# A change to a kernel

A Trainium2 kernel in raw Bass. Each change is traced through the code before it is run; then its result is given, and at the end why.

## The inputs

The reference program's inputs, by name, type and shape:

~~~text
L0_attn_x: float32 [4, 512, 256]
L0_attn_W_K: float32 [16, 128, 256]
L0_attn_W_Q: float32 [16, 128, 256]
L0_attn_W_V: float32 [16, 128, 256]
L0_attn_W_O: float32 [256, 2048]
L0_ffn_down_w: float32 [256, 128]
L0_ffn_down_b: float32 [128]
L0_ffn_up_w: float32 [128, 256]
L0_ffn_up_b: float32 [256]
L0_ffn_router_w: float32 [256, 8]
L0_ffn_router_b: float32 [8]
L0_ffn_shared_w1: float32 [128, 128]
L0_ffn_shared_b1: float32 [128]
L0_ffn_shared_w2: float32 [128, 128]
L0_ffn_shared_b2: float32 [128]
L0_ffn_core_w: float32 [256, 256]
L0_ffn_core_b: float32 [256]
L0_ffn_e0_w1: float32 [128, 128]
L0_ffn_e0_b1: float32 [128]
L0_ffn_e0_w2: float32 [128, 128]
L0_ffn_e0_b2: float32 [128]
L0_ffn_e1_w1: float32 [128, 256]
L0_ffn_e1_b1: float32 [256]
L0_ffn_e1_w2: float32 [256, 128]
L0_ffn_e1_b2: float32 [128]
L0_ffn_e2_w1: float32 [128, 384]
L0_ffn_e2_b1: float32 [384]
L0_ffn_e2_w2: float32 [384, 128]
L0_ffn_e2_b2: float32 [128]
L0_ffn_e3_w1: float32 [128, 512]
L0_ffn_e3_b1: float32 [512]
L0_ffn_e3_w2: float32 [512, 128]
L0_ffn_e3_b2: float32 [128]
L0_ffn_e4_w1: float32 [128, 128]
L0_ffn_e4_b1: float32 [128]
L0_ffn_e4_w2: float32 [128, 128]
L0_ffn_e4_b2: float32 [128]
L0_ffn_e5_w1: float32 [128, 256]
L0_ffn_e5_b1: float32 [256]
L0_ffn_e5_w2: float32 [256, 128]
L0_ffn_e5_b2: float32 [128]
L0_ffn_e6_w1: float32 [128, 384]
L0_ffn_e6_b1: float32 [384]
L0_ffn_e6_w2: float32 [384, 128]
L0_ffn_e6_b2: float32 [128]
L0_ffn_e7_w1: float32 [128, 512]
L0_ffn_e7_b1: float32 [512]
L0_ffn_e7_w2: float32 [512, 128]
L0_ffn_e7_b2: float32 [128]
L0_c: float32 [4, 256]
L0_wmod: float32 [256, 1536]
~~~

## The kernel

This version passes the check below. Parts that the changes do not touch are left out, as marked.

~~~python
from contextlib import ExitStack
import concourse.bass as bass
from concourse import mybir
F32 = mybir.dt.float32
F32R = mybir.dt.float32r
U32 = mybir.dt.uint32
ALU = mybir.AluOpType
ACT = mybir.ActivationFunctionType
AX = mybir.AxisListType
B, S, D, H, DH = 4, 512, 256, 16, 128
NU = B * H
NG = 4
HID = [128, 256, 384, 512, 128, 256, 384, 512]
NC = sum(HID) // 128
ORDER = [3, 2, 0, 1, 4, 5, 6, 7]
PLACE = [n for n, e in enumerate(ORDER) for _ in range(HID[e] // 128)]
LAG = 3
EULER = 2.718281828459045
WARM = 60, 16, 12
INV = 1.0 / float(DH) ** 0.5
BIG = 3.0e38
F_W1, F_DOWN, F_CORE, F_SH1, F_SH2, F_UP, F_RT = 0, 2560, 2816, 3328, 3456, 3584, 3840
F_END = 3856
W2_END = NC * 128
C_ID, C_MASK, C_EXM, C_IOTA, C_COST, C_RB, C_ONE, C_END = 0, 128, 640, 800, 808, 816, 824, 832
B_DOWN, B_SH1, B_B1, B_SH2, B_END = 0, 1, 2, 22, 23
P_OFF = [0, 128, 384, 768]
S_AT = [(1, 0), (2, 256), (1, 128), (0, 0)]
S_ORDER = [(1, [0, 2]), (0, [3]), (2, [1])]
T_BLK = [(0, 4), (4, 3), (8, 2), (7, 1)]
def unit(u):
    return u // 16, (u % 16) // 4, u % 4
def attention_plan():
    pre, post = {}, {}
    fill = {}
    def put(where, i, *events):
        where.setdefault(i, []).extend(events)
    put(post, 0, ("ms",))
    for b in (1, 2, 3):
        i = (0, 2, 5)[b - 1]
        if b == 1:
            put(pre, i, ("h", b, 0))
            put(post, i, ("h", b, 1))
            continue
        fill[i] = [[("st", b, 0)], [("st", b, 1)], [("st", b, 2)], [("st", b, 3)]]
        fill[i + 1] = [[("nm", b, 0)], [("nm", b, 1)]]
        put(post, i + 1, ("h", b, 0))
        put(post, i + 2, ("h", b, 1))
    for n in range(4, 16):
        put(pre, 16 * (n // 4 - 1) + 5 + 2 * (n % 4), ("wh", n))
    for n in range(16, 20):
        put(pre, 34 + n, ("wh", n))
    for b in range(2):
        fill[54 + 4 * b] = [[("st", B + b, k)] for k in range(4)]
        fill[55 + 4 * b] = [[("nm", B + b, 0)], [("nm", B + b, 1)]]
        put(post, 55 + 4 * b, ("h2", b, 0))
        put(post, 56 + 4 * b, ("h2", b, 1))
    put(post, 57, ("r", 0))
    fill[58] = [[("rs", 0, 1), ("rs", 0, 2)]] + fill[58]
    put(post, 58, *[("rp", 0, c) for c in range(4)])
    fill[59] += [[], [("rs", 0, 3)], [("rs", 0, 4)]]
    fill[60] = [[("rs", 0, k)] for k in range(5, 10)]
    fill[61] = [[("rs", 0, 10)], [("rs", 0, 11)]]
    put(post, 60, ("wh", 20))
    plan = [("mod0",)] + [("st", 0, k) for k in range(4)] + [
        ("silu",), ("nb", 0), ("nm", 0, 0), ("nm", 0, 1), ("mod",), ("wh", 0), ("ld", 2),
        ("h", 0, 0), ("h", 0, 1), ("wh", 1), ("ld", 3),
        ("q", 0), ("st", 1, 0), ("st", 1, 1), ("k", 0), ("wh", 2), ("ld", 4), ("S", 0), ("st", 1, 2), ("st", 1, 3),
        ("q", 1), ("ri", 0), ("k", 1), ("norm", 0), ("nb", 1), ("ty", 0), ("nm", 1, 0), ("nm", 1, 1), ("v", 0, 0),
        ("mg",), ("tr", 0), ("S", 1), ("q", 2), ("ri", 1), ("k", 2), ("norm", 1), ("ty", 1), ("pt", 0), ("mh",), ("v", 0, 1),
        ("wh", 3), ("tr", 1)]
    loads = {0: [5]}
    for i, events in pre.items():
        for ev in events:
            if ev[0] == "wh":
                loads.setdefault(i + 1, []).append(ev[1] + 2)
    for i in range(NU - 2):
        steps = list(fill.get(i, []))
        def add(*events):
            for ev in events:
                plan.append(ev)
                if steps and ev[0] in ("S", "q", "wo", "z", "v"):
                    plan.extend(steps.pop(0))
        if i + 2 < NU:
            add(("S", i + 2))
        if i + 3 < NU:
            add(("q", i + 3))
        if i + 2 < NU:
            add(("ri", i + 2))
        if i + 3 < NU:
            add(("k", i + 3))
        if i + 2 < NU:
            add(("norm", i + 2))
        if i >= 2:
            add(("wo", i // 2 - 1, i % 2))
        if i + 2 < NU:
            add(("ty", i + 2), ("v", i // 2 + 1, i % 2))
        if i + 1 < NU:
            add(("pt", i + 1))
        add(*pre.get(i, []))
        add(("z", i))
        if i + 2 < NU:
            add(("tr", i + 2))
        plan += [("ld", n) for n in loads.get(i, [])]
        plan += [ev for group in steps for ev in group]
        plan += post.get(i, [])
    plan += [("dn", 0), ("b1",)] + [("rs", 0, k) for k in range(12, 15)]
    return plan + [("r", 1), ("pt", NU - 1), ("z", NU - 2), ("ld", 22)]
def ffn_plan():
    last = NU // 2 - 1
    at = {}
    def put(t, j, *events):
        at.setdefault((t, j), []).extend(events)
    put(0, 0, ("st", 6, 0), ("st", 6, 1), ("wt", 0), ("wo", last - 1, 0))
    put(0, 1, ("st", 6, 2), ("st", 6, 3), ("wo", last - 1, 1), ("wh", 21))
    put(0, 2, ("wl", 0), ("nm", 6, 0), ("nm", 6, 1), ("z", NU - 1))
    put(0, 3, ("rs", 1, 1), ("rs", 1, 2))
    put(0, 4, ("h2", 2, 0), ("wh", 22))
    put(0, 5, ("wo", last, 0), ("d0", 0))
    put(0, 6, ("wo", last, 1), ("wl", 1), ("d0", 1))
    put(0, 7, ("h2", 2, 1), ("wl", 2), ("wl", 3), ("d0", 2))
    for k, j in enumerate((8, 9, 10, 10)):
        put(0, j, ("st", 7, k))
    for c in range(3):
        put(0, 9 + c, ("dta", c))
    put(0, 12, ("dt",), ("nm", 7, 0))
    put(0, 14, ("nm", 7, 1))
    put(0, 16, ("h2", 3, 0))
    put(0, 19, ("hs", 0, 0))
    put(0, 18, ("h2", 3, 1))
    put(0, 13, ("dn", 1))
    put(1, 1, ("gx", 0, 0), ("hs", 0, 1))
    put(1, 3, ("gx", 0, 1))
    put(1, 6, ("D", 0))
    for b, n in ((1, 5), (2, 26), (3, 47)):
        def at_(i, *events):
            put(*divmod(i, NC + 1), *events)
        if b > 1:
            at_(n, ("r", b))
            at_(n + 1, ("rs", b, 1), ("rs", b, 2))
        for c in range(4):
            at_(n + c if b == 1 else n + 2 + 2 * c, ("rp", b, c))
        for k in range(3, 10):
            at_(n + 10 - 4 * (b == 1) + (k - 3) // 3, ("rs", b, k))
        for k in range(10, 15):
            at_(n + 14 - 4 * (b == 1) + (k - 10) // 3, ("rs", b, k))
        at_(n + 17 - 5 * (b == 1), ("wt", b))
    for t in range(1, B):
        put(t, 2, ("xb", t - 1))
        put(t, 3, ("D", t))
        put(t, 6, ("o", t - 1), ("hs", t, 0))
        put(t, 8, ("gx", t, 0), ("hs", t, 1), ("up", t - 1, 0))
        put(t, 10, ("gx", t, 1), ("up", t - 1, 1))
        if t + 1 < B:
            put(t, 17, ("dn", t + 1))
    put(B - 1, 18, ("xb", B - 1))
    chunks = B * (NC + 1)
    plan, later = [], []
    for n in range(chunks + LAG):
        if n < chunks:
            plan.append(("w1", n))
        if n >= LAG:
            plan.append(("w2", n - LAG))
        plan += at.get(divmod(n, NC + 1), [])
        if n >= LAG and EXP_OF(n - LAG) != EXP_OF(n - LAG + 1):
            t, e = EXP_OF(n - LAG)
            plan.append(("acc", t, e))
            if e and 8 * t + e + 3 < 8 * B:
                later.append(8 * t + e + 3)
        while later and (later[0] < 8 or ("wt", later[0] // 8) in plan):
            plan.append(("wl", later.pop(0)))
    plan += [("o", B - 1), ("up", B - 1, 0), ("up", B - 1, 1)]
    return plan
def EXP_OF(n):
    t, j = divmod(n, NC + 1)
    return t, (0 if j == 0 else 1 + PLACE[j - 1])
MISC = {"h": True, "q": True, "k": True, "v": True, "z": True, "wo": False, "h2": True, "r": False,
        "dn": True, "up": False, "wt": False, "D": False, "mg": False, "ms": False, "dt": False}
BY_V = (0, 1, 21, 22)
ACT_NM = ((0, 1), (1, 0), (1, 1))
OWN = [("acc", B - 1, 8)]
def build(nc, x, ct, wmod, wat, wfa, wfb, cst, bcol, b2, ub, cb, out, scr, scw):
    attention = attention_plan()
    plan = attention + ffn_plan()
    use, rd, last_of, bank_no, used_before = {}, {}, {}, {}, {}
    for n, ev in enumerate(plan):
        if ev[0] in MISC:
# ... lines 188 to 201 left out
    with ExitStack() as ctx:
        def sb(name, cols, dt=F32, parts=128):
            return ctx.enter_context(nc.sbuf_tensor(name, [parts, cols], dt))
        def sem(name):
            return ctx.enter_context(nc.semaphore(name))
        hh, hl = sb("hh", 4096, F32R), sb("hl", 4096, F32R)
        W = [sb("W0", 8192, F32R), sb("W1", 8192, F32R)]
        X = sb("X", 4096)
        tmp = sb("tmp", 1024)
        fb = sb("fb", 1024)
        stage = sb("stage", 2048)
        cc = sb("cc", C_END)
        gab = sb("gab", 1024 + 1280)
# ... lines 215 to 220 left out
        rs = sb("rs", 16)
        sm = sb("sm", 4)
        nb = sb("nb", 4)
        ri = sb("ri", 4)
# ... lines 225 to 232 left out
        with ExitStack() as att:
            def sa(name, cols, dt=F32):
                return att.enter_context(nc.sbuf_tensor(name, [128, cols], dt))
            qk = sa("qk", 2048, F32R)
            PB = sa("PB", 1280)
# ... lines 238 to 249 left out
        PS = [ctx.enter_context(nc.psum_tensor(f"S{n}", [128, 512], F32)) for n in range(3)]
        PT = [ctx.enter_context(nc.psum_tensor(f"T{n}", [128, 512], F32)) for n in range(2)]
        M = [ctx.enter_context(nc.psum_tensor(f"M{n}", [128, 512], F32)) for n in range(3)]
        ident = cc[:, C_ID:C_ID + 128]
        Yt = gab[:, 1024:2304]
        mask = cc[:, C_MASK:C_MASK + 512]
        s_x = [sem(f"s_x{b}") for b in range(B)]
        s_xh, s_nb = sem("s_xh"), sem("s_nb")
        s_ct, s_wm, s_wm2, s_c, s_b, s_bc, s_g, s_gb = (sem(n) for n in ("s_ct", "s_wm", "s_wm2", "s_c", "s_b", "s_bc", "s_g", "s_gb"))
        s_st = [sem("s_st0"), sem("s_st1")]
        s_wh, s_wl, s_wd, s_w1 = sem("s_wh"), sem("s_wl"), sem("s_wd"), sem("s_w1")
        s_sil, s_mod, s_mc, s_gr, s_gd = (sem(n) for n in ("s_sil", "s_mod", "s_mc", "s_gr", "s_gd"))
        mf, mh, me = sem("mf"), sem("mh"), sem("me")
        s_S, s_M, s_E, s_ty = (sem(n) for n in ("s_S", "s_M", "s_E", "s_ty"))
        s_pt = [sem("s_pt0"), sem("s_pt1")]
        s_ph, s_pl = sem("s_ph"), sem("s_pl")
        s_v, s_a, s_mh = sem("s_v"), sem("s_a"), sem("s_mh")
        s_ve, s_r0, s_xn = sem("s_ve"), sem("s_r0"), sem("s_xn")
        s_le = sem("s_le")
        s_f1, s_gh, s_gl, s_o, s_ac = (sem(n) for n in ("s_f1", "s_gh", "s_gl", "s_o", "s_ac"))
        s_y, s_hs, s_xg, s_xl = (sem(n) for n in ("s_y", "s_hs", "s_xg", "s_xl"))
        s_g0, s_gz, s_dt, s_dc = (sem(n) for n in ("s_g0", "s_gz", "s_dt", "s_dc"))
        s_z = sem("s_z")
        s_xb = sem("s_xb")
        s_id = sem("s_id")
        s_ri, s_P3, s_rt, s_st_ = sem("s_ri"), sem("s_P3"), sem("s_rt"), sem("s_st_")
        s_ob, s_d0 = sem("s_ob"), sem("s_d0")
        s_pa, s_oc = sem("s_pa"), sem("s_oc")
        s_ws = [sem(f"s_ws{t}") for t in range(B)]
        s_wb = [sem(f"s_wb{n}") for n in range(4)]
        s_fin, s_out = sem("s_fin"), sem("s_out")
        def bank(ev):
            return (M + PT)[bank_no[ev]]
        def hi_done(eng, n):
            eng.wait_ge(s_w1, 1) if n == 1 else eng.wait_ge(s_wh, n + (n == 0))
        def lo_done(eng, n):
            if n in BY_V:
                eng.wait_ge(s_wd, 1 + BY_V.index(n))
            else:
                eng.wait_ge(s_wl, n - 1)
        def hT(b, k):
            s = slice(b * 1024 + k * 512, b * 1024 + k * 512 + 512)
            return hh[:, s], hl[:, s]
        def hTc(b, k, c):
            s = slice(b * 1024 + k * 512 + c * 128, b * 1024 + k * 512 + c * 128 + 128)
            return hh[:, s], hl[:, s]
        def wt(slot, at, n):
            return W[slot][:, at:at + n], W[slot][:, 4096 + at:4096 + at + n]
        def z_half(u, c2):
            e = u % 2
            return 2 * e + c2 if u // 2 % 2 == 0 else e + 2 * c2
        def zs(u):
            if u == NU - 2:
                both = ur[:, 1024:2048].rearrange("p (s a n) -> p s a n", s=2, a=2)
                return both[:, :, 0], both[:, :, 1]
            n, m = z_half(u, 0), z_half(u, 1)
            both = zt[:].rearrange("p (s a n) -> p s a n", s=4, a=2)[:, n:m + 1:m - n]
            return both[:, :, 0], both[:, :, 1]
        def zc(u, c2, c):
            if u == NU - 2:
                o = 1024 + c2 * 512 + 128 * c
                return ur[:, o:o + 128], ur[:, o + 256:o + 384]
            o = z_half(u, c2) * 512 + 128 * c
            return zt[:, o:o + 128], zt[:, o + 256:o + 384]
        def P_blocks(i, j0, n):
            a = P_OFF[i] + 128 * j0
            return PB[:, a:a + 128 * n].rearrange("p (j s c) -> p j c s", s=32, c=4)
        def Y_blocks(k, n):
            return Yt.rearrange("p (c k r) -> p k c r", c=4, k=10)[:, k:k + 3 * n - 2:3]
        def pt_block(t, j):
            k, n = T_BLK[j]
            return t[:].rearrange("p (b k r) -> p k b r", b=4, k=10)[:, k:k + n]
        def u_at(t):
            o = (t % 2) * 1024
            return ur[:, o:o + 512], ur[:, o + 512:o + 1024]
        def gx_at(t, k):
            o = (t % 2) * 1024 + k * 512
            return gxh[:, o:o + 512], gxl[:, o:o + 512]
        def acc_at(t):
            return stage[:, 1024 + (t % 2) * 512:1536 + (t % 2) * 512]
        def Gs(n):
            o = (n % 4) * 1024
            return Gr[:, o:o + 512], Gr[:, o + 512:o + 1024]
        def wb_at(i):
            o = (i % 2) * 512
            return (gab if i % 4 < 2 else tmp)[:, o:o + 512]
        def wT(t):
            return rows[0:8, 128 + (t % 2) * 512:640 + (t % 2) * 512]
        def xn_at(ev):
            return stage[:, 0:1024] if ev[:2] == ("h2", 3) else tmp[:]
        def lane(pair, a, n):
            return pair[0][:, a:a + n], pair[1][:, a:a + n]
        def piece(n):
            if n < 16:
                return wat[n // 4][:, (n % 4) * 1024:(n % 4) * 1024 + 1024], (n // 4) % 2, (n % 4) * 1024, 1024
            if n < 20:
                a = (n - 16) * 1024
                w = min(1024, F_END - a)
                return wfa[:, a:a + w], 0, a, w
            a = (n - 20) * 1024
            w = min(1024, W2_END - a)
            return wfb[:, a:a + w], 1, a, w
        def piece_after(n):
            if n < 8:
                return None
            if n < 20:
                return ("wo", 8 * (n // 4) - 9, 1)
            return (("q", NU - 1), ("k", NU - 1), ("v", NU // 2 - 1, 1))[n - 20]
# ... lines 358 to 360 left out
        def _(sp):
            def load(n):
                src, _, _, w = piece(n)
                sp.dma_start(stage[:, (n % 2) * 1024:(n % 2) * 1024 + w], src).then_inc(s_st[n % 2], 16)
            def load_x(b):
                sp.dma_start(X[:, b * 1024:b * 1024 + 1024], x[:, b * 1024:b * 1024 + 1024]).then_inc(s_x[b], 16)
            for n, done in enumerate((s_x[0], s_xh)):
                sp.dma_start(X[:, 512 * n:512 * n + 512], x[:, 512 * n:512 * n + 512]).then_inc(done, 16)
            sp.dma_start(cc[:, 0:128], cst[:, 0:128]).then_inc(s_id, 16)
            sp.dma_start(PB[:, 0:1024], wmod[:, 0:1024]).then_inc(s_wm, 16)
            load(0)
            load(1)
            sp.dma_start(cc[:, 128:], cst[:, 128:]).then_inc(s_c, 16)
            load_x(1)
            sp.dma_start(X[:, 2048:4096], wmod[:, 1024:3072]).then_inc(s_wm2, 16)
            for ev in plan:
                if ev[0] == "ms":
                    sp.wait_ge(mf, use[ev] + 1)
                    load_x(2)
                    load_x(3)
                elif ev[0] == "ld":
                    n = ev[1]
                    lo_done(sp, n - 2)
                    load(n)
                elif ev[0] == "wt":
                    t = ev[1]
                    sp.wait_ge(me, use[ev] + 1)
                    sp.dma_start(scw[8 * t:8 * t + 8, :], wT(t)).then_inc(s_ws[t], 16)
                elif ev[0] == "wl":
                    i = ev[1]
                    sp.wait_ge(s_ws[i // 8], 16)
                    if i < 2:
                        sp.wait_ge(me, use[("wo", NU // 2 - 5 + 4 * i, 1)] + 1)
                    elif i < 4:
                        sp.wait_ge(mf, use[("h2", 2, 1)] + 1)
                    else:
                        sp.wait_ge(s_ac, acc_no[divmod(i - 4, 8)[0], (i - 4) % 8 + 1] + 1)
                    row = i // 8 * 8 + ORDER[i % 8]
                    sp.dma_start(wb_at(i), scw[row:row + 1, :].broadcast_to([128, 512])).then_inc(s_wb[i % 4], 16)
                elif ev[0] == "tr":
                    u = ev[1]
                    sp.wait_ge(s_ty, u + 1)
                    if u >= 2:
                        sp.wait_ge(mf, use[("z", u - 2)] + 1)
                    for b in range(4):
                        src = Yt[32 * b:32 * b + 32, :].rearrange("p (c n) -> p c n", c=4)
                        sp.dma_start(ptl[u % 2][:, 320 * b:320 * b + 320].bitcast(F32), src).then_inc(s_pt[u % 2], 16)
                elif ev == ("z", NU - 1):
                    sp.wait_ge(s_gd, 32)
                    sp.wait_ge(s_pt[1], 64 * (NU // 2))
                    flat = scr[1].rearrange("(o b) n -> o (b n)", o=1)
                    sp.dma_start(gab[:, 1024:2048], flat.broadcast_to([128, 1024])).then_inc(s_gb, 16)
                elif ev[0] == "up" and (ev[2] == 1 or ev[1] == B - 1):
                    _, t, c = ev
                    sp.wait_ge(s_fin, 2 * t + c + 1)
                    s = slice(t * 1024 + 512 * c * (t == B - 1), t * 1024 + 512 * (c + 1))
                    sp.dma_start(out[:, s], X[:, s]).then_inc(s_out, 16)
            sp.wait_ge(s_out, 16 * (B + 1))
        @block.gpsimd
        def _(pool):
            pool.memset(rs[:, 12:16], -0.5).then_inc(s_mh, 1)
            pool.memset(ebase[:], float(EULER)).then_inc(s_mh, 1)
            pool.dma_start(bc[:], bcol).then_inc(s_bc, 16)
            pool.dma_start(rows[:, 0:128], b2).then_inc(s_b, 16)
            pool.dma_start(oub[:], ub.broadcast_to([128, 256])).then_inc(s_b, 16)
            pool.dma_start(gab[:, 0:256], cb.broadcast_to([128, 256])).then_inc(s_b, 16)
            ln_no = 0
            for ev in plan:
                if ev[0] == "st" and ev[2] == 3:
                    if ln_no == 0:
                        pool.wait_ge(s_mh, 2)
                    pool.wait_ge(s_ve, ln_no + 1)
                    pool.tensor_tensor(rs[:, 4:8], rs[:, 0:4], rs[:, 12:16], ALU.pow).then_inc(s_r0, 1)
                    ln_no += 1
                if ev[0] == "mg":
                    rg, g1, g2 = rows[0:4, 640:1152], gab[0:4, 0:512], gab[0:4, 512:1024]
                    pool.wait_ge(s_ob, 2)
                    pool.wait_ge(me, use[ev] + 1)
                    pool.tensor_scalar(g2, rg, 0.0, 0.5, ALU.is_ge, ALU.subtract).then_inc(s_gr, 1)
                    pool.wait_ge(s_gr, 1)
                    pool.tensor_tensor(g1, rg, g2, ALU.mult).then_inc(s_gr, 1)
# ... lines 442 to 448 left out
                if ev[0] == "mh":
                    pool.wait_ge(s_gd, 32)
                    flat = scr[0].rearrange("(o b) n -> o (b n)", o=1)
                    pool.dma_start(gab[:, 0:1024], flat.broadcast_to([128, 1024])).then_inc(s_g, 16)
                if ev[0] == "acc" and ev[2] > 0 and ev not in OWN:
                    _, t, e = ev
# ... lines 455 to 459 left out
                if ev[0] == "rp" or (ev[0] == "rs" and ev[2] == 9):
                    pool.wait_ge(s_rt, 15 * ev[1] + (3 if ev[0] == "rp" else 10))
                    if ev[0] == "rp":
                        w, dst, src = 8, rt[:, 64 + 8 * ev[2]:72 + 8 * ev[2]], rt[:, 32 + 8 * ev[2]:40 + 8 * ev[2]]
                    else:
                        w, dst, src = 4, rt[:, 168:172], rt[:, 160:164]
                    pool.tensor_tensor(dst, ebase[:, 0:w], src, ALU.pow).then_inc(s_le, 1)
                if ev == ("wh", 1):
                    _, slot, a, w = piece(1)
                    pool.wait_ge(s_st[1], 16)
                    pool.tensor_copy(wt(slot, a, w)[0], stage[:, 1024:2048]).then_inc(s_w1, 1)
                if ev[0] == "wh" and ev[1] not in BY_V:
                    n = ev[1]
                    _, slot, a, w = piece(n)
                    hi, lo = wt(slot, a, w)
                    hi_done(pool, n)
                    pool.tensor_tensor(lo, stage[:, (n % 2) * 1024:(n % 2) * 1024 + w], hi.bitcast(F32),
                                       ALU.subtract).then_inc(s_wl, 1)
                if ev[0] == "wo":
                    _, p, c2 = ev
                    a = unit(2 * p)[1] * 1024 + c2 * 512
                    pool.wait_ge(me, use[ev] + 1)
                    if p:
                        pool.wait_ge(s_y, 2 * p + c2 - 1)
                    pool.tensor_tensor(X[:, a:a + 512], X[:, a:a + 512], fb[:, c2 * 512:c2 * 512 + 512],
                                       ALU.add).then_inc(s_y, 1)
                if ev[0] == "pt":
                    u = ev[1]
                    for c in range(2):
                        s = slice(640 * c, 640 * c + 640)
                        pool.wait_ge(s_ph, 2 * u + c + 1)
                        pool.tensor_tensor(ptl[u % 2][:, s], ptl[u % 2][:, s].bitcast(F32),
                                           pth[u % 2][:, s].bitcast(F32), ALU.subtract).then_inc(s_pl, 1)
                if ev[0] == "hs":
                    _, t, k = ev
                    pool.wait_ge(me, use[("h2", t, 1)] + 1)
                    pool.wait_ge(mf, use[("h2", 3, 1)] + 1)
                    a, l = hT(t, k)
                    pool.wait_ge(s_xg, 2 * t + k)
                    pool.tensor_tensor(stage[:, 0:512], a.bitcast(F32), l.bitcast(F32), ALU.add).then_inc(s_hs, 1)
                if ev[0] == "xb":
                    t = ev[1]
# ... lines 502 to 518 left out
        def _(act):
            act.dma_start(sil[:, 0:8], ct).then_inc(s_ct, 16)
            def exps(u, ns):
                for n in ns:
                    bk, chunks = S_ORDER[n]
                    act.wait_ge(s_M, 3 * u + n + 1)
                    if u > 0 and n == 0:
                        act.wait_ge(s_ty, u)
                    for i in chunks:
                        w = 128 * (i + 1)
                        a = S_AT[i][1]
                        ins = act.activation(PB[:, P_OFF[i]:P_OFF[i] + w], PS[bk][:, a:a + w], ACT.Exp,
                                             bias=nb[:, i:i + 1], scale=-1.0, accum_out=sm[:, i:i + 1])
                    ins.then_inc(s_E, 1)
            for ev in plan:
# ... lines 534 to 540 left out
                elif kind == "wh" and ev[1] != 1:
# ... lines 542 to 544 left out
                    if piece_after(n):
                        act.wait_ge(mf, use[piece_after(n)] + 1)
                    act.copy(wt(slot, a, w)[0], stage[:, (n % 2) * 1024:(n % 2) * 1024 + w]).then_inc(s_wh, 1)
                elif kind == "nm" and ev[1:] in ACT_NM:
                    _, n, k = ev
# ... lines 550 to 568 left out
                elif kind == "norm":
                    u = ev[1]
                    act.wait_ge(s_ri, u + 1)
                    for i in (1, 0, 2, 3):
                        p = PB[:, P_OFF[i]:P_OFF[i] + 128 * (i + 1)]
                        act.activation(p, p, ACT.Copy, scale=ri[:, i:i + 1]).then_inc(s_P3, 1)
                elif kind in ("q", "k", "v", "z"):
                    act.wait_ge(mf, use[ev] + 1)
# ... lines 577 to 585 left out
                    src = bank(ev)[:].rearrange("p (s n) -> p s n", s=2) if kind == "z" else bank(ev)[:]
                    act.copy(dst, src).then_inc(mh, 1)
                    if kind == "q" and ev[1] >= 2:
                        exps(ev[1] - 1, [1, 2])
# ... lines 590 to 592 left out
                elif kind == "pt":
                    u = ev[1]
                    act.wait_ge(s_pt[u % 2], 64 * (u // 2 + 1))
                    for c in range(2):
                        s = slice(640 * c, 640 * c + 640)
                        act.copy(pth[u % 2][:, s], ptl[u % 2][:, s].bitcast(F32)).then_inc(s_ph, 1)
                elif kind == "dn":
                    t = ev[1]
                    act.wait_ge(mf, use[ev] + 1)
                    if t:
                        act.wait_ge(me, use[("dn", t - 1)] + 1)
                    act.activation(u_at(t)[0], bank(ev)[:], ACT.Gelu,
                                   bias=bc[:, B_DOWN:B_DOWN + 1]).then_inc(mh, 1)
                    act.activation(bank(ev)[:], bank(ev)[:], ACT.Gelu,
                                   bias=bc[:, B_DOWN:B_DOWN + 1]).then_inc(s_v, 1)
                elif kind == "gx":
                    _, t, k = ev
                    act.wait_ge(s_xl, 2 * t + k)
                    if t >= 2:
                        act.wait_ge(mf, use[("up", t - 2, 1)] + 1)
                    act.wait_ge(s_hs, 2 * t + k + 1)
                    act.activation(stage[:, 512:1024], stage[:, 0:512], ACT.Gelu).then_inc(s_v, 1)
                    act.activation(gx_at(t, k)[0], stage[:, 0:512], ACT.Gelu).then_inc(s_xg, 1)
                elif kind == "w1":
                    n = ev[1]
                    t, j = divmod(n, NC + 1)
                    bias = bc[:, B_SH1:B_SH1 + 1] if j == 0 else bc[:, B_B1 + j - 1:B_B1 + j]
                    if n == 0:
                        act.wait_ge(s_ty, NU)
                    act.wait_ge(s_f1, n + 1)
                    act.activation(Gs(n)[0], PS[n % 3][:], ACT.Gelu, bias=bias).then_inc(s_gh, 1)
                    act.activation(PS[n % 3][:], PS[n % 3][:], ACT.Gelu, bias=bias).then_inc(s_v, 1)
        @block.tensor
        def _(pe):
            def mm3(o, lhs, rhs, start, stop, **kw):
                pe.matmul(o, lhs[0], rhs[0], start=start, stop=False, **kw)
                pe.matmul(o, lhs[0], rhs[1], start=False, stop=False, **kw)
                return pe.matmul(o, lhs[1], rhs[0], start=False, stop=stop, **kw)
            pe.wait_ge(s_z, 1)
            def warm(n):
                for _ in range(n):
                    pe.matmul(PT[0][:, 0:128], Dz[:], Dz[:], start=True, stop=True)
            warm(WARM[0])
            ln_no = 0
            for ev in plan:
# ... lines 638 to 700 left out
                elif kind == "S":
# ... lines 702 to 706 left out
                    kk = (qk[:, 1024:1536], qk[:, 1536:2048])
                    for n, (bk, chunks) in enumerate(S_ORDER):
                        if u > 0:
                            pe.wait_ge(s_E, 3 * u - 3 + n + 1)
                        for i in chunks:
                            a, w = S_AT[i][1], 128 * (i + 1)
                            ins = mm3(PS[bk][:, a:a + w], lane(q, 128 * i, 128), lane(kk, 0, w), True, True)
                        ins.then_inc(s_S, 1)
                elif kind == "z":
                    u = ev[1]
                    h = u % 4
                    pe.wait_ge(me, use[("v", u // 2, 1)] + 1)
                    va = (u // 2 % 2) * 1024 + (u % 2) * 128
                    pe.wait_ge(s_pl, 2 * u + 2)
                    for j in range(4):
                        ins = mm3(o[:, 128 * j:512], (vh[:, va + 256 * j:va + 256 * j + 128],
                                                      vl[:, va + 256 * j:va + 256 * j + 128]),
                                  (pt_block(pth[u % 2], j), pt_block(ptl[u % 2], j)), j == 0, j == 3)
                    ins.then_inc(mf, 1)
                elif kind == "wo":
                    _, p, c2 = ev
                    g = unit(2 * p)[0]
                    pe.wait_ge(me, use[("z", 2 * p + 1)] + 1)
# ... lines 730 to 736 left out
                elif kind == "r":
                    b = ev[1]
                    lo_done(pe, 19)
                    pe.wait_ge(me, use[("h2", b, 1)] + 1)
                    both = W[0][:].rearrange("p (a n) -> p a n", a=2)
                    for c in range(4):
# ... lines 743 to 748 left out
                elif kind == "dn":
                    t = ev[1]
                    lo_done(pe, 19)
                    pe.wait_ge(me, use[("h2", t, 1)] + 1)
                    for k in range(2):
                        ins = mm3(o[:], wt(0, F_DOWN + 128 * k, 128), hT(t, k), k == 0, k == 1)
                    ins.then_inc(mf, 1)
                elif kind == "w1":
                    n = ev[1]
                    t, j = divmod(n, NC + 1)
                    if j == 0:
                        pe.wait_ge(me, use[("dn", t)] + 1)
                    if n >= 3:
                        pe.wait_ge(s_gl, n - 2)
                    else:
                        pe.wait_ge(s_E, 3 * NU)
                    a = F_SH1 if j == 0 else F_W1 + 128 * (j - 1)
                    mm3(PS[n % 3][:], wt(0, a, 128), u_at(t), True, True).then_inc(s_f1, 1)
                elif kind == "w2":
                    n = ev[1]
                    t, j = divmod(n, NC + 1)
                    X_ = acc_no[EXP_OF(n)]
# ... lines 771 to 780 left out
                elif kind == "dta":
                    o = bank(("dt",))
                    if ev[1] == 0:
                        lo_done(pe, 22)
                        pe.wait_ge(s_gz, 1)
                        pe.wait_ge(me, use[used_before[("dt",)]] + 1)
                    for c in range(7 * ev[1], min(NC, 7 * ev[1] + 7)):
                        w = wt(1, 128 * c, 128)
# ... lines 789 to 805 left out
                elif kind == "D":
                    t = ev[1]
                    pe.wait_ge(me, use[("wt", t)] + 1)
                    pe.wait_ge(me, use[("dt",)] + 1)
                    pe.matmul(o[:], Dm[0:8, :], wT(t), start=True, stop=True).then_inc(mf, 1)
                elif kind == "up":
# ... lines 812 to 822 left out
        def _(v):
            chain = [0]
            s_l = ctx.enter_context(nc.semaphore("s_l"))
            def link(ins):
                chain[0] += 1
                ins.then_inc(s_l, 1)
                v.wait_ge(s_l, chain[0])
            def bcast(ap, shape):
                return ap.broadcast_to(shape)
            def per(ap):
                return bcast(ap.rearrange("p (a n) -> p a n", n=1), [128, 4, 8])
# ... lines 834 to 886 left out
            def silu():
                v.wait_ge(s_ct, 16)
                v.wait_ge(s_sil, 1)
                link(v.tensor_scalar(sil[:, 16:24], sil[:, 8:16], 1.0, None, ALU.add))
                link(v.reciprocal(sil[:, 16:24], sil[:, 16:24]))
                v.tensor_tensor(sil[:, 16:24], sil[:, 16:24], sil[:, 0:8], ALU.mult).then_inc(s_sil, 1)
            xv = 0
            for ev in plan:
# ... lines 895 to 901 left out
                elif kind == "mg":
                    v.wait_ge(s_b, 48)
                    v.wait_ge(s_bc, 16)
                    v.tensor_tensor(oub[:], oub[:], gab[:, 0:256], ALU.add).then_inc(s_ob, 1)
                    v.tensor_scalar(bc[:, B_SH2:B_SH2 + 1], bc[:, B_SH2:B_SH2 + 1], 0.1, None, ALU.mult).then_inc(s_ob, 1)
                    v.wait_ge(mf, use[ev] + 1)
# ... lines 908 to 921 left out
                elif kind == "st":
# ... lines 923 to 942 left out
                    else:
                        v.wait_ge(s_st_, 3 * n + 3)
                        v.tensor_scalar(rs[:, 0:4], mv[:, 1:8:2], 1e-5, None, ALU.add).then_inc(s_ve, 1)
                elif kind == "nb":
                    n = ev[1]
                    v.wait_ge(s_r0, n + 1)
                    v.scalar_tensor_tensor(out=rs[:, 8:12], in0=mv[:, 0:8:2], scalar=-1.0, in1=rs[:, 4:8],
                                           op0=ALU.mult, op1=ALU.mult).then_inc(s_nb, 1)
                elif kind == "nm" and ev[1:] not in ACT_NM:
                    _, n, k = ev
                    b = n % B
                    dst = stage[:, 0:1024] if n == 7 else tmp[:]
                    if n == 7:
                        v.wait_ge(s_wd, 1 + BY_V.index(22))
                    elif n:
                        v.wait_ge(mf, tmp_read[n - 1])
                    v.wait_ge(s_r0, n + 1)
                    for c in (2 * k, 2 * k + 1):
                        ins = v.tensor_scalar(dst[:, 256 * c:256 * c + 256],
                                              X[:, b * 1024 + 256 * c:b * 1024 + 256 * c + 256],
                                              mv[:, 2 * c:2 * c + 1], rs[:, 4 + c:5 + c], ALU.subtract, ALU.mult)
                    ins.then_inc(s_xn, 1)
                elif kind in ("h", "h2"):
                    _, b, k = ev
                    hi, lo = hT(b, k)
                    xv += 1
                    v.wait_ge(mh, rd[ev] + 1)
                    v.wait_ge(s_v, xv)
                    v.tensor_tensor(lo, bank(ev)[:], hi.bitcast(F32), ALU.subtract).then_inc(me, 1)
                elif kind in ("q", "k", "v", "z"):
                    v.wait_ge(mh, rd[ev] + 1)
# ... lines 974 to 983 left out
                    src = bank(ev)[:].rearrange("p (s n) -> p s n", s=2) if kind == "z" else bank(ev)[:]
                    v.tensor_tensor(lo, src, hi.bitcast(F32), ALU.subtract).then_inc(me, 1)
                elif kind == "S":
                    u = ev[1]
# ... lines 988 to 999 left out
                elif kind == "ri":
                    u = ev[1]
                    v.wait_ge(s_E, 3 * u + 3)
                    if u:
                        v.wait_ge(s_P3, 4 * u)
                    v.reciprocal(ri[:], sm[:]).then_inc(s_ri, 1)
                elif kind == "ty":
                    u = ev[1]
                    if u:
                        v.wait_ge(s_pt[(u - 1) % 2], 64 * ((u - 1) // 2 + 1))
                    for n, i in enumerate((1, 0, 2)):
                        v.wait_ge(s_P3, 4 * u + n + 1)
                        v.transpose(Y_blocks(i, i + 1), P_blocks(i, 0, i + 1))
                    v.wait_ge(s_P3, 4 * u + 4)
                    v.transpose(Y_blocks(3, 3), P_blocks(3, 0, 3))
                    v.transpose(Y_blocks(7, 1), P_blocks(3, 3, 1)).then_inc(s_ty, 1)
                elif kind == "wo":
                    _, p, c2 = ev
                    b = unit(2 * p)[1]
                    v.wait_ge(mf, use[ev] + 1)
                    if p:
                        v.wait_ge(s_y, 2 * p + c2 - 1)
                    if p == 0:
                        v.wait_ge(s_g, 16)
                    ga = gab[:, b * 256:b * 256 + 256].rearrange("p (a n) -> p a n", a=1)
                    v.tensor_tensor(fb[:, c2 * 512:c2 * 512 + 512].rearrange("p (a n) -> p a n", a=2),
                                    bank(ev)[:].rearrange("p (a n) -> p a n", a=2), bcast(ga, [128, 2, 256]),
                                    ALU.mult).then_inc(me, 1)
                elif kind in ("r", "rs"):
                    b, k = ev[1], (0 if kind == "r" else ev[2])
                    if k:
                        v.wait_ge(s_rt, 15 * b + k)
                    router(ev, b, k).then_inc(s_rt, 1)
                elif kind == "d0":
# ... lines 1034 to 1044 left out
                    else:
                        v.wait_ge(s_d0, 2)
                        v.tensor_tensor(z3[:, :, 8:16], gz, z3[:, :, 0:8].bitcast(F32), ALU.subtract).then_inc(s_gz, 1)
                elif kind == "dta" and ev[1] == 2:
                    o = bank(("dt",))
# ... lines 1050 to 1109 left out
                elif kind == "o":
# ... lines 1111 to 1116 left out
                    link(v.tensor_copy(oh[:], acc_at(t)))
                    v.tensor_tensor(ol[:], acc_at(t), oh[:].bitcast(F32), ALU.subtract).then_inc(s_oc, 1)
                elif kind == "dn":
                    v.wait_ge(mh, rd[ev] + 1)
                    xv += 1
                    v.wait_ge(s_v, xv)
                    hi, lo = u_at(ev[1])
                    v.tensor_tensor(lo, bank(ev)[:], hi.bitcast(F32), ALU.subtract).then_inc(me, 1)
                elif kind == "gx":
                    _, t, k = ev
# ... lines 1127 to 1129 left out
                    hi, lo = gx_at(t, k)
                    v.tensor_tensor(lo, stage[:, 512:1024], hi.bitcast(F32), ALU.subtract).then_inc(s_xl, 1)
                elif kind == "w1":
                    n = ev[1]
# ... lines 1134 to 1136 left out
                    hi, lo = Gs(n)
                    v.tensor_tensor(lo, PS[n % 3][:], hi.bitcast(F32), ALU.subtract).then_inc(s_gl, 1)
                elif kind == "up":
                    _, t, c2 = ev
# ... lines 1141 to 1155 left out
def kernel(**inputs):
# ... lines 1157 to 1159 left out
    A = {k: np.asarray(v) for k, v in inputs.items()}
    f = "L0_ffn_"
    def rowsplit(w):
        k = w.shape[0] // 128
        return w.reshape(k, 128, -1).transpose(1, 0, 2).reshape(128, -1)
    def perhead(w):
        return w.reshape(4, 4, 128, 2, 128).transpose(0, 4, 3, 1, 2).reshape(4, 128, 1024)
    wo = A["L0_attn_W_O"].reshape(256, 4, 4, 128).transpose(1, 3, 2, 0).reshape(4, 128, 1024)
# ... lines 1168 to 1172 left out
    b1 = np.concatenate([A[f"{f}e{e}_b1"].reshape(-1, 128).T for e in ORDER], 1)
# ... lines 1174 to 1196 left out
    for name, a in ins.items():
        arrays["in_" + name] = np.ascontiguousarray(a)
        aps[name] = nc.dram_tensor("in_" + name, a.shape, F32, kind="ExternalInput").ap()
    out = nc.dram_tensor("out_0", (128, 4096), F32, kind="ExternalOutput").ap()
    scr = nc.dram_tensor("scr", (2, 4, 256), F32, kind="Internal").ap()
    scw = nc.dram_tensor("scw", (8 * B, 512), F32, kind="Internal").ap()
# ... lines 1203 to 1207 left out
~~~

## The check

Each version is built for the chip and then run in the instruction-level simulator with its race detector on. The run must end, and the outputs must be finite and agree with the reference within bounds. A version can fail by a data race, a semaphore race, a deadlock, NaN or inf, wrong values, a read of memory that it has not written, or a refusal by the build. The simulator fills memory that was never written with NaN and refuses most reads of bytes that still belong to an earlier tile. The race detector takes semaphore waits and drains, with what follows from them, as order. Queue order serves between TensorE's matmuls and transposes, except in the row-tile case below; on another engine it does not order a compute instruction's write after an earlier compute instruction's read, whatever the distance. It also counts as data races, when nothing orders them, two engines on one PSUM bank and 32-partition quadrant, reads included; two matmuls from different row tiles of one tiling mode into one bank and quadrant; and two Pool instructions in which different Q7 cores both read or both write the same 16 partitions, the cores being counted from each operand's start partition. A wait on an engine's compute instruction covers its earlier compute instructions. Most reads of SBUF or PSUM bytes last written under another tensor's name are refused, padding included.

## Change 1, to the kernel above

~~~diff
--- before.py
+++ after.py
@@ -15,6 +15,7 @@
 ORDER = [3, 2, 0, 1, 4, 5, 6, 7]
 PLACE = [n for n, e in enumerate(ORDER) for _ in range(HID[e] // 128)]
 LAG = 3
+FIRST_ACC = 6
 EULER = 2.718281828459045
 WARM = 60, 16, 12
 INV = 1.0 / float(DH) ** 0.5
@@ -55,12 +56,6 @@
         fill[55 + 4 * b] = [[("nm", B + b, 0)], [("nm", B + b, 1)]]
         put(post, 55 + 4 * b, ("h2", b, 0))
         put(post, 56 + 4 * b, ("h2", b, 1))
-    put(post, 57, ("r", 0))
-    fill[58] = [[("rs", 0, 1), ("rs", 0, 2)]] + fill[58]
-    put(post, 58, *[("rp", 0, c) for c in range(4)])
-    fill[59] += [[], [("rs", 0, 3)], [("rs", 0, 4)]]
-    fill[60] = [[("rs", 0, k)] for k in range(5, 10)]
-    fill[61] = [[("rs", 0, 10)], [("rs", 0, 11)]]
     put(post, 60, ("wh", 20))
     plan = [("mod0",)] + [("st", 0, k) for k in range(4)] + [
         ("silu",), ("nb", 0), ("nm", 0, 0), ("nm", 0, 1), ("mod",), ("wh", 0), ("ld", 2),
@@ -74,77 +69,68 @@
         for ev in events:
             if ev[0] == "wh":
                 loads.setdefault(i + 1, []).append(ev[1] + 2)
-    for i in range(NU - 2):
+    for i in range(NU - 3):
         steps = list(fill.get(i, []))
         def add(*events):
             for ev in events:
                 plan.append(ev)
                 if steps and ev[0] in ("S", "q", "wo", "z", "v"):
                     plan.extend(steps.pop(0))
-        if i + 2 < NU:
-            add(("S", i + 2))
-        if i + 3 < NU:
-            add(("q", i + 3))
-        if i + 2 < NU:
-            add(("ri", i + 2))
-        if i + 3 < NU:
-            add(("k", i + 3))
-        if i + 2 < NU:
-            add(("norm", i + 2))
+        add(("S", i + 2), ("q", i + 3), ("ri", i + 2), ("k", i + 3), ("norm", i + 2))
         if i >= 2:
             add(("wo", i // 2 - 1, i % 2))
-        if i + 2 < NU:
-            add(("ty", i + 2), ("v", i // 2 + 1, i % 2))
-        if i + 1 < NU:
-            add(("pt", i + 1))
+        add(("ty", i + 2), ("v", i // 2 + 1, i % 2), ("pt", i + 1))
         add(*pre.get(i, []))
-        add(("z", i))
-        if i + 2 < NU:
-            add(("tr", i + 2))
+        add(("z", i), ("tr", i + 2))
         plan += [("ld", n) for n in loads.get(i, [])]
         plan += [ev for group in steps for ev in group]
         plan += post.get(i, [])
-    plan += [("dn", 0), ("b1",)] + [("rs", 0, k) for k in range(12, 15)]
-    return plan + [("r", 1), ("pt", NU - 1), ("z", NU - 2), ("ld", 22)]
+    u = NU - 1
+    plan += [("S", u), ("ri", u), ("wo", u // 2 - 2, 1), ("b1",), ("r", 0), ("rs", 0, 1), ("rs", 0, 2),
+             ("v", u // 2, 1), ("pt", u - 1)] + [("rp", 0, c) for c in range(4)]
+    return plan + [("dn", 0), ("z", u - 2), ("norm", u), ("ty", u), ("tr", u), ("z", u - 1), ("ld", 22)]
 def ffn_plan():
     last = NU // 2 - 1
     at = {}
     def put(t, j, *events):
         at.setdefault((t, j), []).extend(events)
-    put(0, 0, ("st", 6, 0), ("st", 6, 1), ("wt", 0), ("wo", last - 1, 0))
-    put(0, 1, ("st", 6, 2), ("st", 6, 3), ("wo", last - 1, 1), ("wh", 21))
-    put(0, 2, ("wl", 0), ("nm", 6, 0), ("nm", 6, 1), ("z", NU - 1))
-    put(0, 3, ("rs", 1, 1), ("rs", 1, 2))
-    put(0, 4, ("h2", 2, 0), ("wh", 22))
-    put(0, 5, ("wo", last, 0), ("d0", 0))
-    put(0, 6, ("wo", last, 1), ("wl", 1), ("d0", 1))
-    put(0, 7, ("h2", 2, 1), ("wl", 2), ("wl", 3), ("d0", 2))
-    for k, j in enumerate((8, 9, 10, 10)):
+    put(0, 1, ("wo", last - 1, 0))
+    put(0, 2, ("wo", last - 1, 1), ("rs", 0, 3), ("rs", 0, 4), ("rs", 0, 5))
+    put(0, 3, ("rs", 0, 6), ("rs", 0, 7), ("pt", NU - 1), ("wh", 21))
+    put(0, 4, ("rs", 0, 8), ("rs", 0, 9), ("wh", 22))
+    put(0, 5, ("rs", 0, 10), ("rs", 0, 11), ("z", NU - 1))
+    put(0, 6, ("rs", 0, 12), ("rs", 0, 13), ("rs", 0, 14), ("st", 6, 0), ("st", 6, 1))
+    put(0, 7, ("wo", last, 0), ("st", 6, 2), ("st", 6, 3))
+    put(0, 8, ("wt", 0), ("wl", 0), ("wl", 1), ("wl", 2), ("wo", last, 1), ("wl", 3), ("d0", 0))
+    put(0, 9, ("nm", 6, 0), ("d0", 1))
+    put(0, 10, ("nm", 6, 1), ("d0", 2))
+    for k, j in enumerate((11, 12, 13, 13)):
         put(0, j, ("st", 7, k))
+    put(0, 12, ("h2", 2, 0))
+    put(0, 13, ("dn", 1))
+    put(0, 14, ("h2", 2, 1))
     for c in range(3):
-        put(0, 9 + c, ("dta", c))
-    put(0, 12, ("dt",), ("nm", 7, 0))
-    put(0, 14, ("nm", 7, 1))
-    put(0, 16, ("h2", 3, 0))
-    put(0, 19, ("hs", 0, 0))
-    put(0, 18, ("h2", 3, 1))
-    put(0, 13, ("dn", 1))
-    put(1, 1, ("gx", 0, 0), ("hs", 0, 1))
-    put(1, 3, ("gx", 0, 1))
+        put(0, 15 + c, ("dta", c))
+    put(0, 15, ("nm", 7, 0))
+    put(0, 16, ("nm", 7, 1))
+    put(0, 18, ("dt",), ("h2", 3, 0))
+    put(0, 20, ("h2", 3, 1))
+    put(1, 0, ("hs", 0, 0))
+    put(1, 2, ("gx", 0, 0), ("hs", 0, 1))
+    put(1, 4, ("gx", 0, 1))
     put(1, 6, ("D", 0))
-    for b, n in ((1, 5), (2, 26), (3, 47)):
+    for b, n in ((1, 8), (2, 22), (3, 43)):
         def at_(i, *events):
             put(*divmod(i, NC + 1), *events)
-        if b > 1:
-            at_(n, ("r", b))
-            at_(n + 1, ("rs", b, 1), ("rs", b, 2))
+        at_(n, ("r", b))
+        at_(n + 1, ("rs", b, 1), ("rs", b, 2))
         for c in range(4):
-            at_(n + c if b == 1 else n + 2 + 2 * c, ("rp", b, c))
+            at_(n + 2 + (1 + (b > 1)) * c, ("rp", b, c))
         for k in range(3, 10):
-            at_(n + 10 - 4 * (b == 1) + (k - 3) // 3, ("rs", b, k))
+            at_(n + (10 if b > 1 else 6) + (k - 3) // 3, ("rs", b, k))
         for k in range(10, 15):
-            at_(n + 14 - 4 * (b == 1) + (k - 10) // 3, ("rs", b, k))
-        at_(n + 17 - 5 * (b == 1), ("wt", b))
+            at_(n + (14 if b > 1 else 10) + (k - 10) // 3, ("rs", b, k))
+        at_(n + (21 if b > 1 else 15), ("wt", b))
     for t in range(1, B):
         put(t, 2, ("xb", t - 1))
         put(t, 3, ("D", t))
@@ -162,12 +148,13 @@
         if n >= LAG:
             plan.append(("w2", n - LAG))
         plan += at.get(divmod(n, NC + 1), [])
-        if n >= LAG and EXP_OF(n - LAG) != EXP_OF(n - LAG + 1):
-            t, e = EXP_OF(n - LAG)
+        m = n - LAG
+        if m >= 0 and EXP_OF(m) != EXP_OF(m + 1) and EXP_OF(m) != (0, 1) or m == FIRST_ACC:
+            t, e = EXP_OF(m) if m != FIRST_ACC else (0, 1)
             plan.append(("acc", t, e))
             if e and 8 * t + e + 3 < 8 * B:
                 later.append(8 * t + e + 3)
-        while later and (later[0] < 8 or ("wt", later[0] // 8) in plan):
+        while later and ("wt", later[0] // 8) in plan and ("wl", 3) in plan:
             plan.append(("wl", later.pop(0)))
     plan += [("o", B - 1), ("up", B - 1, 0), ("up", B - 1, 1)]
     return plan
@@ -262,7 +249,7 @@
         mf, mh, me = sem("mf"), sem("mh"), sem("me")
         s_S, s_M, s_E, s_ty = (sem(n) for n in ("s_S", "s_M", "s_E", "s_ty"))
         s_pt = [sem("s_pt0"), sem("s_pt1")]
-        s_ph, s_pl = sem("s_ph"), sem("s_pl")
+        s_ph, s_pl, s_pv = sem("s_ph"), sem("s_pl"), sem("s_pv")
         s_v, s_a, s_mh = sem("s_v"), sem("s_a"), sem("s_mh")
         s_ve, s_r0, s_xn = sem("s_ve"), sem("s_r0"), sem("s_xn")
         s_le = sem("s_le")
@@ -328,15 +315,15 @@
         def acc_at(t):
             return stage[:, 1024 + (t % 2) * 512:1536 + (t % 2) * 512]
         def Gs(n):
-            o = (n % 4) * 1024
+            o = (n + 2) % 4 * 1024
             return Gr[:, o:o + 512], Gr[:, o + 512:o + 1024]
         def wb_at(i):
-            o = (i % 2) * 512
-            return (gab if i % 4 < 2 else tmp)[:, o:o + 512]
+            o = (i % 4 > 1) * 512
+            return (gab if i % 4 in (0, 3) else tmp)[:, o:o + 512]
         def wT(t):
             return rows[0:8, 128 + (t % 2) * 512:640 + (t % 2) * 512]
         def xn_at(ev):
-            return stage[:, 0:1024] if ev[:2] == ("h2", 3) else tmp[:]
+            return stage[:, 0:1024] if ev[:2] in (("h2", 2), ("h2", 3)) else tmp[:]
         def lane(pair, a, n):
             return pair[0][:, a:a + n], pair[1][:, a:a + n]
         def piece(n):
@@ -389,10 +376,10 @@
                 elif ev[0] == "wl":
                     i = ev[1]
                     sp.wait_ge(s_ws[i // 8], 16)
-                    if i < 2:
-                        sp.wait_ge(me, use[("wo", NU // 2 - 5 + 4 * i, 1)] + 1)
-                    elif i < 4:
-                        sp.wait_ge(mf, use[("h2", 2, 1)] + 1)
+                    if i in (0, 3):
+                        sp.wait_ge(me, use[("wo", NU // 2 - 5 + 4 * (i == 3), 1)] + 1)
+                    elif i < 3:
+                        sp.wait_ge(mf, use[("h2", 1, 1)] + 1)
                     else:
                         sp.wait_ge(s_ac, acc_no[divmod(i - 4, 8)[0], (i - 4) % 8 + 1] + 1)
                     row = i // 8 * 8 + ORDER[i % 8]
@@ -485,7 +472,7 @@
                                        ALU.add).then_inc(s_y, 1)
                 if ev[0] == "pt":
                     u = ev[1]
-                    for c in range(2):
+                    for c in range(1 if u == NU - 2 else 2):
                         s = slice(640 * c, 640 * c + 640)
                         pool.wait_ge(s_ph, 2 * u + c + 1)
                         pool.tensor_tensor(ptl[u % 2][:, s], ptl[u % 2][:, s].bitcast(F32),
@@ -617,7 +604,7 @@
                     n = ev[1]
                     t, j = divmod(n, NC + 1)
                     bias = bc[:, B_SH1:B_SH1 + 1] if j == 0 else bc[:, B_B1 + j - 1:B_B1 + j]
-                    if n == 0:
+                    if n == 2:
                         act.wait_ge(s_ty, NU)
                     act.wait_ge(s_f1, n + 1)
                     act.activation(Gs(n)[0], PS[n % 3][:], ACT.Gelu, bias=bias).then_inc(s_gh, 1)
@@ -717,7 +704,9 @@
                     h = u % 4
                     pe.wait_ge(me, use[("v", u // 2, 1)] + 1)
                     va = (u // 2 % 2) * 1024 + (u % 2) * 128
-                    pe.wait_ge(s_pl, 2 * u + 2)
+                    pe.wait_ge(s_pl, 2 * u + 2 - (u >= NU - 2))
+                    if u == NU - 2:
+                        pe.wait_ge(s_pv, 1)
                     for j in range(4):
                         ins = mm3(o[:, 128 * j:512], (vh[:, va + 256 * j:va + 256 * j + 128],
                                                       vl[:, va + 256 * j:va + 256 * j + 128]),
@@ -951,8 +940,8 @@
                 elif kind == "nm" and ev[1:] not in ACT_NM:
                     _, n, k = ev
                     b = n % B
-                    dst = stage[:, 0:1024] if n == 7 else tmp[:]
-                    if n == 7:
+                    dst = stage[:, 0:1024] if n >= 6 else tmp[:]
+                    if n == 6:
                         v.wait_ge(s_wd, 1 + BY_V.index(22))
                     elif n:
                         v.wait_ge(mf, tmp_read[n - 1])
@@ -1013,6 +1002,11 @@
                     v.wait_ge(s_P3, 4 * u + 4)
                     v.transpose(Y_blocks(3, 3), P_blocks(3, 0, 3))
                     v.transpose(Y_blocks(7, 1), P_blocks(3, 3, 1)).then_inc(s_ty, 1)
+                elif ev == ("pt", NU - 2):
+                    s = slice(640, 1280)
+                    v.wait_ge(s_ph, 2 * NU - 2)
+                    v.tensor_tensor(ptl[0][:, s], ptl[0][:, s].bitcast(F32), pth[0][:, s].bitcast(F32),
+                                    ALU.subtract).then_inc(s_pv, 1)
                 elif kind == "wo":
                     _, p, c2 = ev
                     b = unit(2 * p)[1]
~~~

### Trace

**1. Hunks in diff order.**
- `FIRST_ACC = 6` is added.
- The `r`/`rs`/`rp` events of batch 0 leave `attention_plan`'s fill and post.
- The unit loop stops at i = 60. A hand-written tail covers unit 63, with `norm`/`ty`/`tr` 63 after `dn 0`, and `pt 63` moved out.
- `ffn_plan` is re-timed: router, `wo`, `z 63`, `nm`/`h2` 2 and 3, `dta`/`dt`, `hs`/`gx`, `wt`.
- `acc (0,1)` is postponed, and the `later` condition changes.
- Semaphore `s_pv` is new.
- `Gs` rotates by two slots of `Gr`.
- `wb_at` remaps onto gab/tmp.
- `xn_at` sends `h2` 2 to stage, and the `wl` waits change.
- Pool `pt 62` does one half, while Vector does the other.
- ACT's `s_ty` wait moves from n = 0 to n = 2.
- `z` waits change.
- `nm 6` goes to stage, with new waits for n = 6 and 7.

**2. Unit coverage.** The last trip, i = 60, emits S 62, q 63, ri 62, k 63, norm 62, wo(29,0), ty 62, v(31,0), pt 61, z 60, tr 62. The tail emits S 63, ri 63, wo(29,1), v(31,1), pt 62, z 61, norm/ty/tr 63, z 62. `ffn_plan` gives wo(30,·), pt 63, z 63, wo(31,·). Each appears once. `wh 20` follows i = 60 and `ld 22` ends the tail, so `lo_done(sp, 20)` has its producer ahead of it.

**3. Does unit 63 deadlock in the tail?** Vector `ri 63` waits s_E 192 and s_P3 252. Norm 62 gives 252. The exps of unit 63 wait s_ty 63, which ty 62 gives. ACT then runs v, pt 62, dn 0, z 61 and norm 63. pt 62 waits s_pt[0] 2048 from tr 62, which waits on z 60. z 61 on the PE needs s_pl 124 from pt 61. ty 63 waits s_pt[0] 2048. tr 63 waits s_ty 64 and z 61. No wait points to a later event on its own chain. The code that issues the last exps is partly left out, but S 63 still precedes ri 63.

**4. Counts of `s_pl`, `s_ph`, `s_pv`.** ACT raises s_ph to 126 after pt 62 and to 128 after pt 63. Pool gives s_pl 124 after 61, 125 after 62 and 127 after 63. z 62 waits 2·62+2−1 = 125 plus s_pv 1, and z 63 waits 127. Vector waits `s_ph, 2 * NU - 2` = 126, so both ACT reads of ptl[0] are over and pth[0] is written. Its columns 640:1280 are disjoint from Pool's 0:640. Earlier PE reads of ptl[0] by z 60 precede tr 62's DMA, hence also s_ph. The operands are SBUF tensors at partition 0 and are legal for Vector. The s_pv threshold has one producer.

**5. z and ur.** z 62 writes ur[1024:2048], which is also `u_at(1)`. dn 1 at (0,13) comes after wo(31,1) at (0,8) on the PE. ACT's write waits mf for dn 1, which covers the earlier reads. z 63 uses zt halves 1 and 3, which wo(30,·) reads. Those are at (0,1) and (0,2), and z 63 is at (0,5). ACT waits mf for z 63, hence for them.

**6. Router order.** For b = 0, r/rs1/rs2 and the rp events stand in the tail, rs 3–14 in (0,2)–(0,6), and wt at (0,8). For b = 1, r is at 8, rs 1,2 at 9, rp at 10–13, rs 3–9 at 14–16, rs 10–14 at 18–19, and wt at 23 = (1,2). For b = 2, r is at 22, rs 1,2 at 23, rp at 24–30, rs 3–14 at 32–37, and wt at 43. For b = 3, r is at 43 after wt 2, and wt is at 64. The sequence rises by 15 per batch, matching `15 * b + k`. Can r 2 at 22, before wt 1 at 23, disturb rt? Previously r 1 also preceded wt 0, and rs(2,1) still follows wt 1 at chunk 23. The router body is left out. D 1 at (1,3) = 24 follows wt 1, D 2 at 45 follows 43, and D 3 at 66 follows 64.

**7. Weights and `acc`.** PLACE gives (0,1) to m = 1..4, (0,2) to 5..7 and (0,3) to 8. acc(0,0) comes at n = 3, acc(0,1) at n = 9 and acc(0,2) at n = 10. If two accumulator banks alternate, expert 3's first w2 is at n = 11, after acc(0,1). The bank lines of w2 are left out. wl 0..3 stand at (0,8) after wt 0, before acc(0,1). wl 4 waits for acc(0,1), whose slot (i%4 = 0) it reuses. The append gives i+4 each time, so slots still match.

**8. `wb_at` bytes.** i = 0 takes gab[0:512], last read by wo of batch 1, p = 27. The wait is NU//2−5 = 27. i = 3 takes gab[512:1024], read for batches 2 and 3 up to p = 31, and its wait is 31. i = 1, 2 take tmp. nm 6 and 7 now write stage, so the last printed tmp reader is h2(1,1), which is the wait. These close exactly.

**9. stage[0:1024].** nm 6 waits s_wd for piece 22, which lies in this half. nm 6 is at (0,9) and (0,10), h2 2 at 12 and 14, and nm 7 at 15 and 16 with `tmp_read[6]`. That table's construction is left out. It plausibly covers h2(2,1). hs(0,0) at (1,0) waits mf for h2(3,1) at (0,20).

**10. Does `st 7` overwrite mv while nm 6 reads it?** st 7 now falls at 11, 12, 13, 13, and nm 6's last part at 10. Formerly h2(2,1) stood between them. Vector's w1 wait reaches back only to earlier s_gl values, so it does not cover nm(6,1). h2(2,0)'s evacuation at (0,12) would cover it before st(7,2) and st(7,3). Which step writes mv, and its waits, are left out. This stays a doubt, not a finding.

**11. dta.** It spans (0,15)–(0,17), with dt first at (0,18) before h2(3,0). No MISC event lies between, so its bank is not lent out. D events wait for dt.

**12. `Gs` and `s_ty`.** Gs(0) and Gs(1) are now Gr[2048:4096], Gs(2) is Gr[0:1024]. ACT waits s_ty 64 only at n = 2. Does Gr[2048:4096] share bytes with PB or another live attention buffer? qk (2048) and PB (1280) come first among the attention buffers. If Gr began at qk's base, PB would fall under Gs(0) and norm/ty 63 would race it. If a 2048-column tensor precedes Gr, PB lies in Gr[0:1280] and the new wait is exact. Gr's declaration is left out. Rotation and moved wait fit the second layout: without rotation, n = 2 alone would serve the first. Vector's lo write waits on ACT through s_gh, so it inherits the wait. The delayed z 63 also lets all of Gr be written before it, and that depends on the same unseen layout.

**13. D/gx timing.** hs(0,1) is at (1,2), gx(0,1) at (1,4) and up 0 at (1,8). hs(1,0) at (1,6) waits s_xg 2, which gx(0,1) gives.

**14. Weighing.** All printed counts and chains close. The riskiest new access is ACT's write of Gs(0) before ty 63. The matching pair of `(n + 2) % 4` and `if n == 2` bounds it, with the layout unseen. The st 7 reordering is second. A pass is forecast. If it fails, a data race is the likely form.

Verdict before the run: it passes the check (chance of passing: 66 in 100).

### Result

The version passed the check. It also gave the right result on a Trainium2 chip.

## Why change 1 passed

A near version deadlocked:

~~~text
DeadlockException: Deadlock detected!
simulate(): machine quiescent with 21 timeline(s) still parked — deadlock:
  core 0 I-1135: parked on SemWait { wait: SyncWait { sync_type: semaphore, id: 148, ant_name: Some("s_ac"), wait_mode: sem_ge_imm, wait_value: Some(2), wait_reg: None }, receive_overhead_ns: 35 }
  core 0 I-11734: parked on SemWait { wait: SyncWait { sync_type: semaphore, id: 172, ant_name: Some("s_wb0"), wait_mode: sem_ge_imm, wait_value: Some(16), wait_reg: None }, receive_overhead_ns: 7 }
[cut]
~~~

From that version to this one:

~~~diff
--- before.py
+++ after.py
@@ -16,4 +16,5 @@
 PLACE = [n for n, e in enumerate(ORDER) for _ in range(HID[e] // 128)]
 LAG = 3
+FIRST_ACC = 6
 EULER = 2.718281828459045
 WARM = 60, 16, 12
@@ -119,5 +120,5 @@
     put(1, 4, ("gx", 0, 1))
     put(1, 6, ("D", 0))
-    for b, n in ((1, 10), (2, 22), (3, 43)):
+    for b, n in ((1, 8), (2, 22), (3, 43)):
         def at_(i, *events):
             put(*divmod(i, NC + 1), *events)
@@ -130,5 +131,5 @@
         for k in range(10, 15):
             at_(n + (14 if b > 1 else 10) + (k - 10) // 3, ("rs", b, k))
-        at_(n + (21 if b > 1 else 16), ("wt", b))
+        at_(n + (21 if b > 1 else 15), ("wt", b))
     for t in range(1, B):
         put(t, 2, ("xb", t - 1))
@@ -148,10 +149,11 @@
             plan.append(("w2", n - LAG))
         plan += at.get(divmod(n, NC + 1), [])
-        if n >= LAG and EXP_OF(n - LAG) != EXP_OF(n - LAG + 1):
-            t, e = EXP_OF(n - LAG)
+        m = n - LAG
+        if m >= 0 and EXP_OF(m) != EXP_OF(m + 1) and EXP_OF(m) != (0, 1) or m == FIRST_ACC:
+            t, e = EXP_OF(m) if m != FIRST_ACC else (0, 1)
             plan.append(("acc", t, e))
             if e and 8 * t + e + 3 < 8 * B:
                 later.append(8 * t + e + 3)
-        while later and (later[0] < 8 or ("wt", later[0] // 8) in plan):
+        while later and ("wt", later[0] // 8) in plan and ("wl", 3) in plan:
             plan.append(("wl", later.pop(0)))
     plan += [("o", B - 1), ("up", B - 1, 0), ("up", B - 1, 1)]
~~~

The place most easily broken is the first `acc` with e > 0. With LAG = 3, expert (0,1) ends at m = 4, so the near version put `acc (0,1)` at n = 7. `("wt", 0)` and `("wl", 0)` stand at (0,8). `later[0] < 8` also let `wl 4` into the plan at n = 7. SP's `wl 4` then starts with `sp.wait_ge(s_ws[i // 8], 16)`, which only `wt 0`, later in SP's own order, can meet.

The message fits. `s_wb0` ≥ 16 is the weight row that `wl 0` loads, and its waiter is likely Vector's `acc (0,1)`. `s_ac` ≥ 2 is likely Pool's part of that `acc`. SP's own wait would be in the cut part. Vector blocked in `acc (0,1)` would probably not reach its share of `wt 0` either, but those lines are left out.

Here `m == FIRST_ACC` moves `acc (0,1)` to n = 9, after `wt 0` and `wl 0`. The `while` now demands `("wt", 0)` and `("wl", 3)` in the plan before `wl 4`. `acc (0,1)` still precedes `acc (0,2)` at n = 10 and expert 3's first `w2` at n = 11. The diff also moves `wt 1` from chunk 10 + 16 = 26 to 8 + 15 = 23. In the near version it stood after `D 1` at (1,3) = 24, whose PE step waits `me` for `wt 1`. That was likely a second deadlock further on, which the message does not reach. The deciding rule, that each engine runs the plan in order and blocks at its first unmet wait, comes from the code.

The trace in hindsight. Step 7 decided it: it places `wl` 0 to 3 after `wt 0` and before `acc(0,1)` at n = 9, which is the order the near version lacked. It did not say what the old order would do. Step 6 checked the other order that the near version lacked, `D 1` at 24 after `wt 1` at 23. The counts of steps 3, 4, 6 and 8 hold on recounting. Steps 9, 10 and 12 rested on left-out lines: `tmp_read`, the `mv` writes and the place of `Gr`. The pass settles for the simulator that `st 7` does not race `nm 6` and that `Gs(0)` and `Gs(1)` may be written before `ty 63` is done. The unseen accumulator banks of step 7 and the `rt` question of step 6 raised no failure either.

To carry over. When one plan drives several engines and an event is moved later, check that every consumer now stands after it in that order, including events appended by a condition such as `later[0] < 8`, and that no engine's wait needs its own later instruction.
